# A change to a kernel

A Trainium2 kernel in Tile for eight cores. Each change is traced through the code before it is run; then its result is given, and at the end why.

## The inputs

From the reference program:

~~~python
kernel_name = 'mk_decoder_postln_d1_seqx_r4_af434f'
~~~

The reference program's inputs, by name, type and shape, before any split over the cores:

~~~text
x: bfloat16 [8, 256, 512]
ctx_512: bfloat16 [8, 256, 128]
L0_attn_w_in: bfloat16 [2048, 512]
L0_attn_w_out: bfloat16 [512, 1024]
L0_attn_conv_w: bfloat16 [1024, 1, 4]
L0_attn_conv_b: bfloat16 [1024]
L0_attn_D: bfloat16 [1024]
L0_xattn_Wq: bfloat16 [512, 512]
L0_xattn_Wkv_expand: bfloat16 [1024, 128]
L0_xattn_Wout: bfloat16 [512, 512]
L0_ffn_W_router: bfloat16 [512, 8]
L0_ffn_We_gate: bfloat16 [8, 512, 352]
L0_ffn_We_up: bfloat16 [8, 512, 352]
L0_ffn_We_down: bfloat16 [8, 352, 512]
L0_ffn_Ws_gate: bfloat16 [512, 704]
L0_ffn_Ws_up: bfloat16 [512, 704]
L0_ffn_Ws_down: bfloat16 [704, 512]
~~~

## The kernel

This version passes the check below.

~~~python
import random
from concourse.kernels.custom_comms.operand import get_peer_info
from concourse.libnrt import ArmIdentity
import concourse.bass as bass
import concourse.tile as tile
from concourse import mybir
from concourse.masks import make_identity
from concourse.libnrt import PhysicalAddress
from concourse.replica_groups import get_dma_mask_from_physical, logical_to_physical_core_id
BF = mybir.dt.bfloat16
F32 = mybir.dt.float32
ACT = mybir.ActivationFunctionType
ALU = mybir.AluOpType
AX = mybir.AxisListType
NEG = -1.0e30
EVERY = 14.8
CAP = 56
START = 11.9
SEED, ODDS = 323, 0.03
LIMIT = 0x42600000
def input_shard_spec():
    b = ("core_a", "core_b", "hbm")
    h, ab = "hbm", ("core_a", "core_b")
    return {"x": (b, None, None), "ctx_512": (b, None, None), "L0_attn_w_out": (None, b), "L0_attn_D": (b,),
            "L0_xattn_Wq": (h, ab), "L0_xattn_Wout": (h, ab), "L0_xattn_Wkv_expand": (b, None)}
def is_ap(x):
    return hasattr(x, "tensor") and hasattr(x, "free_size")
class Lane:
    def __init__(self, board, engine, kind):
        self.board, self.engine, self.kind, self.free = board, engine, kind, 0.0
    def __getattr__(self, name):
        f = getattr(self.engine, name)
        if name in ("dma_start", "remote_dma"):
            return f
        def call(*a, **k):
            aps = [x for x in list(a) + list(k.values()) if is_ap(x)]
            out = k["out"] if "out" in k else aps[0]
            self.board.note(self, name, out, [x for x in aps if x is not out], k)
            return f(*a, **k)
        return call
    def cost(self, name, out, ins, k):
        n = max(x.free_size() for x in [out] + ins)
        psum = any("PSUM" in str(x.space) for x in [out] + ins)
        half = all("bfloat16" in str(x.dtype) for x in [out] + ins)
        scal = sum(1 for x in ins if x.free_size() == 1 and n > 1)
        if self.kind == "act":
            return n / 1200.0 + (0.051 if psum else 0.093) + 0.093 * scal
        if self.kind == "pool":
            return 0.505 if k.get("op") == ALU.pow else n / 500.0 + 0.08 if name == "tensor_tensor" else n / 980.0 + 0.05
        wide = any(s == 0 for x in ins for s, c in list(x.ap)[1:] if c > 1)
        fast = half and name in ("tensor_copy", "tensor_tensor", "tensor_scalar") and not wide and not (psum and name == "tensor_tensor")
        return n / (1920.0 if fast else 960.0) + (0.12 if name == "reciprocal" else 0.065) + (0.0 if fast else 0.05) * scal
class Board:
    def __init__(self, pe):
        self.pe, self.now, self.keys, self.posted, self.ready, self.last, self.aside = pe, 0.0, {}, [], {}, 0.0, False
        self.slots, self.read, self.gate, self.count = [], {}, {}, {}
        self.turn = random.Random(SEED)
    def note(self, lane, name, out, ins, k):
        start = max([lane.free] + [self.ready.get(x.tensor.name, 0.0) for x in ins])
        lane.free = start + lane.cost(name, out, ins, k)
        self.ready[out.tensor.name] = lane.free + 0.13
        for x in ins:
            self.read[x.tensor.name] = lane.free + 0.13
        if not self.aside:
            self.last = max(self.last, lane.free + 0.13)
    def slot(self, tile):
        name = tile.tensor.name
        if len(self.slots) == 8:
            old = min(self.slots, key=lambda n: self.read.get(n, 1e9))
            self.slots.remove(old)
            self.gate[name] = self.read.get(old, 0.0)
        self.slots.append(name)
    def step(self, o, ins, cols, rows, share):
        self.now = max([self.now, self.gate.get(o.tensor.name, 0.0)] + [self.ready.get(x.tensor.name, 0.0) for x in ins])
        k = int((self.now + START) / 3.4133)
        busy = [self.count.get(k - i, 4096.0 if k - i < 4 else 0.0) > 3060 for i in (1, 2)]
        ns = 0.8333 if not busy[0] else 0.4167 if not busy[1] or k == 4 else 0.5128
        cost = max(cols, 48) * ns * 0.001 / share
        self.count[k] = self.count.get(k, 0.0) + cols * rows / 128.0
        self.now += cost
        self.ready[o.tensor.name] = self.now + 0.19
    def matmul(self, o, lhsT, rhs, **kw):
        rows = lhsT.shape[0]
        self.step(o, [lhsT, rhs], o.free_size(), rows, 4 if rows == 32 else 2 if o.shape[0] == 64 else 1)
        self.pe.matmul(o, lhsT, rhs, **kw)
    def transpose(self, o, i, ident):
        self.step(o, [i], o.free_size(), 128, 1)
        self.pe.transpose(o, i, ident)
    def post(self, key):
        self.posted.append(key)
    def at(self, *xs):
        return "side", max([x if isinstance(x, float) else self.ready.get(x.tensor.name, 0.0) for x in xs])
    def spawn(self, chain):
        self.live.append([0.0, None, chain, True])
    def run(self, *chains):
        live = self.live = [[0.0, None, c, False] for c in chains]
        while live:
            for c in live:
                if c[1] in self.keys:
                    c[0], c[1] = max(c[0], self.keys[c[1]]), None
            can = [c for c in live if c[1] is None]
            assert can, [c[1] for c in live]
            side = [c for c in can if c[3] and c[0] <= self.now]
            order = sorted(side, key=lambda c: c[0]) if side else sorted(can, key=lambda c: max(c[0], self.now))
            best = order[0]
            if len(order) > 1 and order[1][0] <= self.now and self.turn.random() < ODDS:
                best = order[1]
            if not side:
                self.now = max(self.now, best[0])
            self.last = best[0]
            try:
                y = next(best[2])
            except StopIteration:
                live.remove(best)
                y = None
            done = max(self.last, best[0] if best[3] else self.now)
            for key in self.posted:
                self.keys[key] = done
            self.posted = []
            best[3] = False
            if isinstance(y, tuple):
                if y[0] == "on":
                    best[1] = y[1]
                else:
                    best[0], best[3] = max(best[0], y[1]), y[0] == "side"
            else:
                best[0] = done if y is None else self.now + y
def kernel(tc, ins, outs):
    nc = tc.nc
    out = outs[0]
    D = nc.sync
    T = Board(nc.tensor)
    V, S, G = Lane(T, nc.vector, "dve"), Lane(T, nc.scalar, "act"), Lane(T, nc.gpsimd, "pool")
    E = mybir.EngineType
    with tc.sbuf_pool(name="w", bufs=1) as wp, tc.sbuf_pool(name="a", bufs=1) as ap_, \
            tc.sbuf_pool(name="r", bufs=4) as rp, tc.psum_pool(name="ps", bufs=8) as pp, \
            tc.manual_schedule(engines={E.PE, E.Activation, E.DVE, E.SP, E.Pool}):
        def ps(shape, dtype=F32):
            t = pp.tile(shape, dtype, name="ps", tag="ps")
            T.slot(t[:])
            return t
        def evac(o, i, key=None):
            key = key or ("evac", o.tensor.name, o.offset)
            def chain():
                yield T.at(i)
                a, v = (max(e.free, T.now) + e.cost("tensor_copy", o, [i], {}) for e in (S, V))
                if a < v:
                    S.copy(o, i)
                else:
                    V.tensor_copy(o, i)
                T.post(key)
            T.spawn(chain())
            return "on", key
        zero = wp.tile([128, 512], BF, name="zero", tag="SG")
        V.memset(zero[:], 0.0)
        idle = ps([128, 512])
        for i in range(6):
            nc.tensor.matmul(idle[:], zero[:, 0:128], zero[:], start=True, stop=True, skip_group_check=True)
        ident = wp.tile([128, 128], BF, name="ident")
        make_identity(nc, ident[:])
        x_sb = ap_.tile([128, 2, 512], BF, name="x_sb")
        D.dma_start(out=x_sb[:], in_=ins["x"][0].rearrange("(t p) c -> p t c", p=128))
        win_n = wp.tile([128, 16, 512], BF, name="win_n", tag="A")
        win_src = ins["L0_attn_w_in"].rearrange("(k p) c -> p k c", p=128)
        def load_win(q, i):
            q.dma_start(out=win_n[:, 2 * i:2 * i + 2, :], in_=win_src[:, 2 * i:2 * i + 2, :])
        load_win(S, 0)
        load_win(D, 1)
        load_win(S, 4)
        wo_s = wp.tile([128, 4, 128], BF, name="wo_s")
        D.dma_start(out=wo_s[:], in_=ins["L0_attn_w_out"].rearrange("(k p) d -> p k d", p=128))
        wq_s = wp.tile([128, 2, 128], BF, name="wq_s")
        S.dma_start(out=wq_s[:], in_=ins["L0_xattn_Wq"].rearrange("(k p) d -> p k d", p=128))
        wx_s = wp.tile([128, 2, 128], BF, name="wx_s")
        D.dma_start(out=wx_s[:], in_=ins["L0_xattn_Wout"].rearrange("(k p) d -> p k d", p=128))
        wkv_s = wp.tile([128, 128], BF, name="wkv_s")
        S.dma_start(out=wkv_s[:], in_=ins["L0_xattn_Wkv_expand"][:, :])
        for i in (5, 2, 3, 6, 7):
            load_win(D, i)
        dd = wp.tile([128, 1], BF, name="dd")
        G.dma_start(out=dd[:], in_=ins["L0_attn_D"].rearrange("(p k) -> p k", k=1), allow_slow_non_contiguous=True)
        cwr = wp.tile([8, 4 * 128], BF, name="cwr")
        G.dma_start(out=cwr[:], in_=ins["L0_attn_conv_w"].rearrange("(k p) o j -> k (p o j)", p=128))
        cbr = wp.tile([8, 128], BF, name="cbr")
        G.dma_start(out=cbr[:], in_=ins["L0_attn_conv_b"].rearrange("(k p) -> k p", p=128))
        ctx_sb = ap_.tile([128, 2, 128], BF, name="ctx_sb")
        D.dma_start(out=ctx_sb[:], in_=ins["ctx_512"][0].rearrange("(t p) c -> p t c", p=128))
        mine = wp.tile([128, 1152], BF, name="mine", tag="Q1")
        wr = wp.tile([128, 4, 8], BF, name="wr")
        D.dma_start(out=wr[:], in_=ins["L0_ffn_W_router"].rearrange("(k p) e -> p k e", p=128))
        turn = wp.tile([1, 8], BF, name="turn")
        def heavy_loads():
            D.dma_start(out=turn[:], in_=mine[0:1, 0:8])
            for o, i in heavy:
                D.dma_start(out=o, in_=i)
        heavy = []
        wsg = wp.tile([128, 4, 704], BF, name="wsg")
        heavy.append((wsg[:], ins["L0_ffn_Ws_gate"].rearrange("(k p) h -> p k h", p=128)))
        wsu = wp.tile([128, 4, 704], BF, name="wsu")
        heavy.append((wsu[:], ins["L0_ffn_Ws_up"].rearrange("(k p) h -> p k h", p=128)))
        wsd = wp.tile([128, 6, 512], BF, name="wsd")
        V.memset(wsd[0:64, 5, :], 0.0)
        heavy.append((wsd[:, 0:5, :], ins["L0_ffn_Ws_down"][0:640, :].rearrange("(k p) h -> p k h", p=128)))
        heavy.append((wsd[64:128, 5, :], ins["L0_ffn_Ws_down"][640:704, :]))
        weg = wp.tile([128, 4, 2816], BF, name="weg")
        weu = wp.tile([128, 4, 2816], BF, name="weu")
        wed = wp.tile([128, 8, 3, 512], BF, name="wed", tag="A")
        wed_src = ins["L0_ffn_We_down"]
        for e in range(8):
            heavy.append((weg[:, :, 352 * e:352 * e + 352], ins["L0_ffn_We_gate"][e].rearrange("(k p) h -> p k h", p=128)))
            heavy.append((weu[:, :, 352 * e:352 * e + 352], ins["L0_ffn_We_up"][e].rearrange("(k p) h -> p k h", p=128)))
        for i in range(2):
            es = slice(4 * i, 4 * i + 4)
            for c in range(2):
                heavy.append((wed[:, es, c, :], wed_src[es, 128 * c:128 * c + 128, :].rearrange("e p c -> p e c")))
            heavy.append((wed[32:128, es, 2, :], wed_src[es, 256:352, :].rearrange("e p c -> p e c")))
        mask = wp.tile([128, 4, 128], BF, name="mask")
        G.memset(mask[:], 0.0)
        G.affine_select(out=mask[:], in_=mask[:], compare_op=ALU.is_ge, fill=NEG, base=0, pattern=[[0, 4], [-1, 128]], channel_multiplier=1)
        tri = wp.tile([128, 128], BF, name="tri")
        G.memset(tri[:], 1.0)
        G.affine_select(out=tri[:], in_=tri[:], compare_op=ALU.is_ge, fill=0.0, base=0, pattern=[[1, 128]], channel_multiplier=-1)
        iota_f = wp.tile([128, 128], F32, name="iota_f")
        G.iota(iota_f[:], pattern=[[1, 128]], base=1, channel_multiplier=0, allow_small_or_imprecise_dtypes=True)
        iota = wp.tile([128, 64], BF, name="iota")
        mhalf = wp.tile([128, 1], F32, name="mhalf")
        V.memset(mhalf[:], -0.5)
        every = wp.tile([128, 8, 1152], BF, name="every", tag="EV")
        xT = wp.tile([128, 4, 256], BF, name="xT", tag="XT")
        p = ps([128, 4, 256], BF)
        for t in range(2):
            for c in range(4):
                T.transpose(p[:, c, 128 * t:128 * t + 128], x_sb[:, t, 128 * c:128 * c + 128], ident[:])
        V.tensor_copy(xT[:, 0:2], p[:, 0:2])
        S.copy(xT[:, 2:4], p[:, 2:4])
        def own_share():
            p = ps([128, 8, 128], BF)
            p2 = ps([128, 128], BF)
            for c in range(4):
                T.transpose(p[:, c, :], wo_s[:, c, :], ident[:])
            for c in range(2):
                T.transpose(p[:, 4 + c, :], wq_s[:, c, :], ident[:])
                T.transpose(p[:, 6 + c, :], wx_s[:, c, :], ident[:])
            T.transpose(p2[:], wkv_s[:], ident[:])
            V.tensor_scalar(mine[:, 0:512], p[:, 0:4, :].rearrange("p a b -> p (a b)"), dd[:], None, op0=ALU.mult)
            S.copy(mine[:, 512:1024], p[:, 4:8, :].rearrange("p a b -> p (a b)"))
            V.tensor_copy(mine[:, 1024:1152], p2[:])
            with tc.collective(replica_groups=[list(range(8))], shared_outs=[every[:]], sems=1) as cc:
                cc.remote_dma_broadcast_einops(every[:], mine[:], remote_sem=cc.sems[0], repeat="R p f -> S p R f")
                cc.wait_inc(cc.sems[0], 16, acquire=[every[:]])
            heavy_loads()
        cw = wp.tile([128, 4, 8], F32, name="cw")
        selb = wp.tile([8, 8, 128], BF, name="selb", tag="Q2")
        sel4 = wp.tile([128, 4, 128], BF, name="sel4")
        def taps():
            p = ps([128, 4, 8], BF)
            for j in range(4):
                T.transpose(p[:, j, :], cwr[:].rearrange("k (p j) -> k p j", j=4)[:, :, j], ident[0:8, 0:8])
            V.tensor_copy(cw[:], p[:])
            V.tensor_copy(selb[:], ident[0:8, 0:8].unsqueeze(2).broadcast_to([8, 8, 128]))
            G.tensor_copy(iota[:], iota_f[:, 0:64])
            G.tensor_copy(sel4[:, :, :], ident[:, 0:4].unsqueeze(2).broadcast_to([128, 4, 128]))
            for r in range(1, 4):
                G.tensor_copy(sel4[32 * r:32 * r + 32, :, :], ident[32 * r:32 * r + 32, 32 * r:32 * r + 4].unsqueeze(2).broadcast_to([32, 4, 128]))
        diag = wp.tile([128, 8, 4, 128], BF, name="diag", tag="DG")
        def mkdiag(dt):
            for k in range(4):
                if k == 2:
                    S.activation(diag[:, dt, k, :], ident[:], ACT.Copy, scale=cw[:, k, dt:dt + 1])
                else:
                    (V if k < 2 else G).tensor_scalar(diag[:, dt, k, :], ident[:], cw[:, k, dt:dt + 1], None, op0=ALU.mult)
        winT = wp.tile([128, 4, 2048], BF, name="winT", tag="B")
        xi = [wp.tile([128, 8, 132], BF, name="xi%d" % t, tag="XI%d" % t) for t in range(2)]
        V.memset(xi[0][:, :, 0:4], 0.0)
        hT = [ap_.tile([128, 8, 128], BF, name="hT%d" % t) for t in range(2)]
        def win_T(i):
            p = ps([128, 4, 256], BF)
            for j in range(2):
                for c in range(4):
                    T.transpose(p[:, c, 128 * j:128 * j + 128], win_n[:, 2 * i + j, 128 * c:128 * c + 128], ident[:])
            evac(winT[:, :, 256 * i:256 * i + 256], p[:], ("win", i))
        def silu(z):
            w = rp.tile([128, 512], BF, name="w", tag="w", bufs=4)
            S.activation(w[:], z, ACT.Silu)
            return w
        def win_chain():
            for n, i in enumerate((0, 1, 4, 5, 2, 3, 6, 7)):
                yield ("at", 0.8 * n + (1.6 if n > 2 else 0.0))
                win_T(i)
                if n == 2:
                    yield 0.0
                    own_share()
                    yield 0.0
                    taps()
                if n > 2:
                    for j in ((0, 1, 2), (3, 4), (5,), (6,), (7,))[n - 3]:
                        mkdiag(j)
        def mixer(t):
            ts_ = slice(128 * t, 128 * t + 128)
            sg = []
            for g in (0, 2, 1, 3):
                yield ("on", ("win", 2 * g))
                p = ps([128, 4, 128])
                for j in range(4):
                    if j == 2:
                        yield ("on", ("win", 2 * g + 1))
                    o = 512 * g + 128 * j
                    for c in range(4):
                        T.matmul(p[:, j, :], winT[:, c, o:o + 128], xT[:, c, ts_], start=(c == 0), stop=(c == 3))
                    yield 0.0
                if g < 2:
                    if t == 1 and g == 0:
                        yield ("on", ("xi", 0, 1))
                        G.tensor_copy(xi[1][:, :, 0:4], xi[0][:, :, 128:132])
                    evac(xi[t][:, 4 * g:4 * g + 4, 4:132], p[:], ("xi", t, g))
                else:
                    sg.append(silu(p[:].rearrange("p a b -> p (a b)")))
            if t == 1:
                warm = rp.tile([128, 1], F32, name="warm", bufs=1)
                S.activation(warm[:], mhalf[:], ACT.Exp)
                T.post("exp")
                for i in range(4):
                    G.memset(wed[0:32, 2 * i:2 * i + 2, 2, :], 0.0)
            for g in range(2):
                yield ("on", ("xi", t, g))
                p = ps([128, 4, 128])
                T.matmul(p[:], cbr[:], selb[:, 4 * g:4 * g + 4, :], start=True, stop=False, skip_group_check=True)
                for j in range(4):
                    for k in range(4):
                        T.matmul(p[:, j, :], diag[:, 4 * g + j, k, :], xi[t][:, 4 * g + j, 1 + k:129 + k], start=False, stop=(k == 3), skip_group_check=True)
                    yield 0.0
                def gate(g, z):
                    h = hT[t][:, 4 * g:4 * g + 4, :].rearrange("p a b -> p (a b)")
                    if t == 0:
                        sc = silu(z)
                        yield T.at(sc[:], sg[g][:])
                        V.tensor_tensor(h, sc[:], sg[g][:], op=ALU.mult)
                    else:
                        yield T.at(z, S.free)
                        th = rp.tile([128, 512], F32, name="th", tag="th", bufs=2)
                        S.activation(th[:], z, ACT.Tanh, scale=0.5)
                        yield T.at(th[:], V.free)
                        w = rp.tile([128, 512], BF, name="w", tag="w", bufs=4)
                        V.scalar_tensor_tensor(w[:], th[:], 1.0, z, op0=ALU.add, op1=ALU.mult)
                        yield T.at(w[:])
                        V.scalar_tensor_tensor(h, w[:], 0.5, sg[g][:], op0=ALU.mult, op1=ALU.mult)
                    T.post(("hT", t, g))
                T.spawn(gate(g, p[:].rearrange("p a b -> p (a b)")))
            yield 0.0
            yield ("on", ("hT", t, 0))
            yield ("at", EVERY)
            p = ps([128, 512])
            T.matmul(p[:], ident[:], x_sb[:, t, :], start=True, stop=False)
            for k in range(8):
                if k == 4:
                    yield ("on", ("hT", t, 1))
                T.matmul(p[:], hT[t][:, k, :], every[:, k, 0:512], start=False, stop=(k == 7))
            yield from layernorm_split(p[:], x1h[:, t, :], x1l[:, t, :], ("x1l", t))
        ctxT = ap_.tile([128, 256], BF, name="ctxT")
        kT = ap_.tile([128, 4, 256], BF, name="kT")
        va = ap_.tile([128, 2, 16, 33], BF, name="va")
        def ctx_kv():
            yield ("at", 7.5)
            p = ps([128, 2, 128], BF)
            for t in range(2):
                T.transpose(p[:, t, :], ctx_sb[:, t, :], ident[:])
            yield evac(ctxT[:], p[:].rearrange("p a b -> p (a b)"))
            yield ("at", EVERY)
            done = []
            for i in range(2):
                p = ps([128, 2, 256])
                for j in range(2):
                    T.matmul(p[:, j, :], every[:, 2 * i + j, 1024:1152], ctxT[:], start=True, stop=True)
                done.append(evac(kT[:, 2 * i:2 * i + 2, :], p[:]))
                yield 0.0
            V.memset(va[:, :, :, 32:33], 1.0)
            for t in range(2):
                p = ps([128, 16, 32])
                T.matmul(p[:].rearrange("p a b -> p (a b)"), ctxT[:, 128 * t:128 * t + 128], every[:, 4:8, 1024:1152], start=True, stop=True)
                done.append(evac(va[:, t, :, 0:32], p[:]))
                yield 0.0
            yield from done
            T.post("kv")
        def ln_stats(v):
            st = rp.tile([128, 6], F32, name="st")
            V.bn_stats(st[:], v)
            mv = rp.tile([128, 2], F32, name="mv")
            V.bn_aggr(mv[:], st[:])
            rs = rp.tile([128, 1], F32, name="rs")
            V.tensor_scalar(rs[:], mv[:, 1:2], 1e-5, None, op0=ALU.add)
            G.tensor_tensor(rs[:], rs[:], mhalf[:], op=ALU.pow)
            return mv, rs
        def layernorm_split(v, hi, lo, key):
            yield T.at(v)
            mv, rs = ln_stats(v)
            yield T.at(rs[:])
            V.tensor_scalar(hi, v, mv[:, 0:1], rs[:], op0=ALU.subtract, op1=ALU.mult)
            done = V.free + 0.13
            nb = rp.tile([128, 1], F32, name="nb")
            V.scalar_tensor_tensor(nb[:], mv[:, 0:1], -1.0, rs[:], op0=ALU.mult, op1=ALU.mult)
            def rest():
                yield T.at(nb[:])
                y32 = rp.tile([128, 512], F32, name="y32", bufs=2)
                S.activation(y32[:], v, ACT.Identity, bias=nb[:], scale=rs[:])
                yield T.at(y32[:])
                G.tensor_tensor(lo, y32[:], hi, op=ALU.subtract)
                T.post(key)
            T.spawn(rest())
            yield ("at", done)
        def transpose_act(dst, src):
            p = ps([128, 4, 128], BF)
            for c in range(4):
                T.transpose(p[:, c, :], src[:, 128 * c:128 * c + 128], ident[:])
            yield evac(dst, p[:])
        x1h = ap_.tile([128, 2, 512], BF, name="x1h")
        x1l = ap_.tile([128, 2, 512], BF, name="x1l")
        x1T = ap_.tile([128, 2, 4, 128], BF, name="x1T")
        x2h = ap_.tile([128, 2, 512], BF, name="x2h")
        x2l = ap_.tile([128, 2, 512], BF, name="x2l")
        x2T = ap_.tile([128, 2, 4, 128], BF, name="x2T")
        x2lT = wp.tile([128, 2, 4, 128], BF, name="x2lT", tag="XT")
        pTb = wp.tile([128, 2, 16, 128], BF, name="pTb", tag="DG")
        pTa = wp.tile([128, 16, 128], BF, name="pTa", tag="C")
        isd = 1.0 / (32.0 ** 0.5)
        def attention(t):
            nk = 128 * (t + 1)
            tp = 4 if t == 0 else 2
            yield from transpose_act(x1T[:, t], x1h[:, t, :])
            qT = rp.tile([128, 4, 128], BF, name="qT", bufs=2)
            p = ps([128, 4, 128])
            for j in range(4):
                for c in range(4):
                    T.matmul(p[:, j, :], every[:, 2 * c + j // 2, 512 + 128 * (j % 2):640 + 128 * (j % 2)], x1T[:, t, c, :], start=(c == 0), stop=(c == 3))
            on_qT = evac(qT[:], p[:])
            def masked(banks):
                for r in range(4):
                    T.matmul(banks[r][:, :, nk - 128:nk], ident[:], mask[:, 0:tp, :], start=True, stop=False, skip_group_check=True)
            if t == 0:
                yield 0.0
                banks = [ps([128, tp, nk]) for r in range(4)]
                masked(banks)
            yield on_qT
            yield ("on", "kv")
            nm = rp.tile([128, 4, 32], BF, name="nm", bufs=2)
            V.memset(nm[:], 0.0)
            for t0 in range(0, 4, tp):
                if t0 or t:
                    banks = [ps([128, tp, nk]) for r in range(4)]
                    masked(banks)
                for j in range(tp):
                    for r in range(4):
                        rr = slice(32 * r, 32 * r + 32)
                        T.matmul(banks[r][:, j, :], qT[rr, t0 + j, :], kT[rr, t0 + j, 0:nk], start=False, stop=(j == tp - 1), skip_group_check=True)
                for r in range(4):
                    yield T.at(banks[r][:], V.free)
                    V.tensor_reduce(nm[:, r, t0:t0 + tp], banks[r][:], axis=AX.X, op=ALU.max, negate=True)
                yield None if t0 + tp == 4 else 0.0
            p = ps([128, 128], BF)
            T.transpose(p[:], nm[:].rearrange("p a b -> p (a b)"), ident[:])
            nmT = rp.tile([128, 128], BF, name="nmT", bufs=2)
            on_nmT = evac(nmT[:], p[:])
            yield 0.0
            pT = [pTa[:]] if t == 0 else [pTb[:, 0], pTb[:, 1]]
            for kt in range(t + 1):
                yield 0.0
                ks = slice(128 * kt, 128 * kt + 128)
                banks = [ps([128, 4, 128]) for r in range(4)]
                for j in range(4):
                    for r in range(4):
                        rr = slice(32 * r, 32 * r + 32)
                        T.matmul(banks[r][:, j, :], kT[rr, j, ks], qT[rr, j, :], start=(j == 0), stop=False, skip_group_check=True)
                yield on_nmT
                for j in range(4):
                    for r in range(4):
                        rr = slice(32 * r, 32 * r + 32)
                        T.matmul(banks[r][:, j, :], sel4[rr, j, :], nmT[rr, :], start=False, stop=(j == 3), skip_group_check=True)
                yield ("on", "exp")
                def causal(r, pr, when):
                    yield ("side", when)
                    if max(V.free, when) + 0.4 < max(G.free, when) + 0.6:
                        V.tensor_tensor(pr, pr, tri[:].unsqueeze(1).broadcast_to([128, 4, 128]), op=ALU.mult)
                    else:
                        G.affine_select(out=pr, in_=pr, compare_op=ALU.is_ge, fill=0.0, base=0, pattern=[[0, 4], [1, 128]], channel_multiplier=-1)
                    T.post(("causal", t, r))
                for r in range(4):
                    yield T.at(banks[r][:], S.free)
                    pr = pT[kt][:, 4 * r:4 * r + 4, :]
                    S.activation(pr, banks[r][:], ACT.Exp, scale=isd)
                    if kt == t:
                        T.spawn(causal(r, pr, S.free + 0.13))
            for r in range(4):
                yield ("on", ("causal", t, r))
            po = [ps([128, 8, 33]), ps([128, 8, 33])]
            for h in [4 * j + r for i in range(2) for r in range(4) for j in (2 * i, 2 * i + 1)]:
                r, j = h % 4, h // 4
                for kt in range(t + 1):
                    T.matmul(po[h // 8][:, h % 8, :], pT[kt][:, 4 * r + j, :], va[:, kt, h, :], start=(kt == 0 and h in (0, 8)), stop=(kt == t), skip_group_check=True)
            o_n = rp.tile([128, 16, 32], BF, name="o_n", bufs=2)
            rc = rp.tile([128, 16], F32, name="rc")
            for i, q in enumerate(po):
                yield T.at(q[:])
                V.reciprocal(rc[:, 8 * i:8 * i + 8], q[:, :, 32])
                V.tensor_tensor(o_n[:, 8 * i:8 * i + 8, :], q[:, :, 0:32], rc[:, 8 * i:8 * i + 8].unsqueeze(2).broadcast_to([128, 8, 32]), op=ALU.mult)
            yield
            oT = rp.tile([128, 4, 128], BF, name="oT", bufs=2)
            yield from transpose_act(oT[:], o_n[:].rearrange("p a b -> p (a b)"))
            yield ("on", ("x1l", t))
            p = ps([128, 512])
            T.matmul(p[:], ident[:], x1h[:, t, :], start=True, stop=False)
            T.matmul(p[:], ident[:], x1l[:, t, :], start=False, stop=False)
            for c in range(4):
                T.matmul(p[:], oT[:, c, :], every[:, 2 * c:2 * c + 2, 768:1024], start=False, stop=(c == 3))
            yield from layernorm_split(p[:], x2h[:, t, :], x2l[:, t, :], ("x2l", t))
            yield from transpose_act(x2T[:, t], x2h[:, t, :])
            T.post(("x2T", t))
            yield 0.0
            yield ("on", ("x2l", t))
            yield from transpose_act(x2lT[:, t], x2l[:, t, :])
        most = rp.tile([1, 1], F32, name="most", bufs=1)
        def router(t, st):
            p = ps([128, 8])
            for c in range(4):
                T.matmul(p[:], x2T[:, t, c, :], wr[:, c, :], start=(c == 0), stop=False)
            for c in range(4):
                T.matmul(p[:], x2lT[:, t, c, :], wr[:, c, :], start=False, stop=(c == 3))
            yield T.at(p[:])
            lg = p
            m8 = rp.tile([128, 8], F32, name="m8")
            V.max(m8[:], lg[:])
            mk = rp.tile([128, 8], BF, name="mk%d" % t, bufs=1)
            V.tensor_scalar(mk[:], lg[:], m8[:, 1:2], None, op0=ALU.is_ge)
            mask_done = V.free + 0.13
            ex = rp.tile([128, 8], F32, name="ex")
            V.tensor_scalar(ex[:], lg[:], m8[:, 0:1], None, op0=ALU.subtract)
            sm = rp.tile([128, 1], F32, name="sm")
            def soft():
                yield T.at(ex[:])
                S.activation(ex[:], ex[:], ACT.Exp, accum_out=sm[:])
                T.post(("ex", t))
            T.spawn(soft())
            yield ("at", mask_done)
            p = ps([128, 8])
            T.matmul(p[:], tri[:], mk[:], start=True, stop=True)
            pos = rp.tile([128, 8], BF, name="pos%d" % t, bufs=1)
            yield T.at(p[:])
            V.tensor_tensor(pos[:], p[:], mk[:], op=ALU.mult)
            P = rp.tile([128, 8, CAP], BF, name="P", bufs=2)
            V.tensor_tensor(P[:], iota[:, 0:CAP].unsqueeze(1).broadcast_to([128, 8, CAP]), pos[:].unsqueeze(2).broadcast_to([128, 8, CAP]), op=ALU.is_equal)
            cmb = rp.tile([128, 8], BF, name="cmb%d" % t, bufs=1)
            Pc = rp.tile([128, 8, 64], BF, name="Pc", bufs=2)
            G.memset(Pc[:, :, CAP:64], 0.0)
            def weighted():
                yield ("on", ("ex", t))
                yield T.at(sm[:])
                V.reciprocal(sm[:], sm[:])
                V.scalar_tensor_tensor(cmb[:], ex[:], sm[:], mk[:], op0=ALU.mult, op1=ALU.mult)
                yield T.at(cmb[:])
                G.tensor_tensor(Pc[:, :, 0:CAP], P[:], cmb[:].unsqueeze(2).broadcast_to([128, 8, CAP]), op=ALU.mult)
                T.post(("Pc", t))
            T.spawn(weighted())
            st["P"], st["Pc"], st["mk"], st["pos"], st["cmb"] = P, Pc, mk, pos, cmb
            T.post(("P", t))
            yield 0.0
            if t == 1:
                p = ps([1, 16])
                T.matmul(p[:, 0:8], tri[:, 127:128], s0["mk"][:], start=True, stop=False, skip_group_check=True)
                T.matmul(p[:, 8:16], tri[:, 127:128], mk[:], start=False, stop=True, skip_group_check=True)
                T.aside = True
                V.tensor_reduce(most[:], p[:], axis=AX.X, op=ALU.max)
                T.aside = False
                T.post("most")
            yield
        def second_pass(acc, scr, banks):
            v, a, pe = nc.vector, nc.scalar, nc.tensor
            flat = scr[:].rearrange("p a b -> p (a b)")
            at = [0]
            def part(n):
                at[0] += n
                return flat[:, at[0] - n:at[0]]
            wg, wu, wd = part(1408), part(1408), part(1536)
            P, Pc, PcT, Xg, hr, Y = part(128), part(128), part(128), part(512), part(384), part(512)
            th, w = part(768).bitcast(F32), part(384)
            late, share = part(2).bitcast(F32), part(2).bitcast(F32)
            b0, b1 = banks
            with tc.For_i(0, 8, 1) as e:
                v.tensor_copy(wg.rearrange("p (c h) -> p c h", c=4), weg[:, :, bass.ds(e * 352, 352)])
                a.copy(wu.rearrange("p (c h) -> p c h", c=4), weu[:, :, bass.ds(e * 352, 352)])
                v.tensor_copy(wd, wed[:].rearrange("p e k c -> p (e k c)")[:, bass.ds(e * 1536, 1536)])
                for t, st in enumerate((s0, s1)):
                    v.tensor_scalar(late, st["pos"][:, bass.ds(e, 1)], float(-CAP), None, op0=ALU.add)
                    v.tensor_copy(share, st["cmb"][:, bass.ds(e, 1)])
                    v.tensor_scalar(P, iota_f[:], late, None, op0=ALU.is_equal)
                    v.tensor_scalar(Pc, P, share, None, op0=ALU.mult)
                    for c in range(4):
                        pe.matmul(b0[:, 128 * c:128 * c + 128], x2h[:, t, 128 * c:128 * c + 128], P, start=True, stop=True, skip_group_check=True)
                    a.copy(Xg, b0[:])
                    pe.transpose(b1[:, 0:64].bitcast(BF), Pc, ident[:])
                    v.tensor_copy(PcT, b1[:, 0:64].bitcast(BF))
                    for wx, p in ((wg, b0), (wu, b1)):
                        for k in range(3):
                            for c in range(4):
                                o = 352 * c + min(128 * k, 224)
                                pe.matmul(p[:, 128 * k:128 * k + 128], wx[:, o:o + 128], Xg[:, 128 * c:128 * c + 128], start=(c == 0), stop=(c == 3), skip_group_check=True)
                    a.activation(th, b0[:, 0:384], ACT.Tanh, scale=0.5)
                    v.scalar_tensor_tensor(w, th, 1.0, b0[:, 0:384], op0=ALU.add, op1=ALU.mult)
                    v.scalar_tensor_tensor(hr, w, 0.5, b1[:, 0:384], op0=ALU.mult, op1=ALU.mult)
                    for k in range(3):
                        pe.matmul(b0[:], hr[:, 128 * k:128 * k + 128], wd[:, 512 * k:512 * k + 512], start=(k == 0), stop=(k == 2), skip_group_check=True)
                    a.copy(Y, b0[:])
                    pe.matmul(acc[t][:], PcT, Y, start=False, stop=False, skip_group_check=True)
        def silu_mul(dst, pg, pu, n, key):
            def chain():
                yield T.at(pg, S.free)
                th = rp.tile([128] + n, F32, name="th", tag="th", bufs=2)
                S.activation(th[:], pg, ACT.Tanh, scale=0.5)
                yield T.at(th[:], V.free)
                w = rp.tile([128] + n, BF, name="w", tag="w", bufs=4)
                V.scalar_tensor_tensor(w[:], th[:], 1.0, pg, op0=ALU.add, op1=ALU.mult)
                yield T.at(w[:], pu)
                V.scalar_tensor_tensor(dst, w[:], 0.5, pu, op0=ALU.mult, op1=ALU.mult)
                T.post(key)
            T.spawn(chain())
        def shared(t, st):
            yield ("on", ("x2T", t))
            hs = hs_all[:, t]
            st["hs"] = hs
            for g in range(2):
                pg, pu = ps([128, 3, 128]), ps([128, 3, 128])
                for w, p in ((wsg, pg), (wsu, pu)):
                    for j in range(3):
                        o = min(128 * (3 * g + j), 576)
                        for c in range(4):
                            T.matmul(p[:, j, :], w[:, c, o:o + 128], x2T[:, t, c, :], start=(c == 0), stop=(c == 3))
                    yield 0.0
                silu_mul(hs[:, 3 * g:3 * g + 3, :].rearrange("p a b -> p (a b)"), pg[:].rearrange("p a b -> p (a b)"), pu[:].rearrange("p a b -> p (a b)"), [384], ("hs", t, g))
        def experts(t, st):
            P, Pc = st["P"], st["Pc"]
            Xg = wp.tile([128, 4, 8 * CAP], BF, name="Xg", tag="SG")
            on_Xg = []
            for c in range(4):
                p = ps([128, 8 * CAP])
                T.matmul(p[:], x2h[:, t, 128 * c:128 * c + 128], P[:].rearrange("p e s -> p (e s)"), start=True, stop=True)
                on_Xg.append(evac(Xg[:, c, :], p[:]))
                yield 0.0
            yield ("on", ("Pc", t))
            PcT = rp.tile([128, 4, 128], BF, name="PcT", bufs=2)
            yield from transpose_act(PcT[:], Pc[:].rearrange("p e s -> p (e s)"))
            yield from on_Xg
            hr = wp.tile([128, 8, 3, 64], BF, name="hr", tag="Q1")
            G.memset(hr[:, :, :, CAP:64], 0.0)
            for i in range(4):
                pg, pu = ps([128, 2, 3, CAP]), ps([128, 2, 3, CAP])
                for w, p in ((weg, pg), (weu, pu)):
                    for j in range(2):
                        e = 2 * i + j
                        yield ("at", 21.5 + 2.3 * e)
                        for k in range(3):
                            o = 352 * e + min(128 * k, 224)
                            for c in range(4):
                                T.matmul(p[:, j, k, :], w[:, c, o:o + 128], Xg[:, c, CAP * e:CAP * e + CAP], start=(c == 0), stop=(c == 3))
                f = "p a b c -> p (a b) c"
                silu_mul(hr[:, 2 * i:2 * i + 2, :, 0:CAP].rearrange(f), pg[:].rearrange(f), pu[:].rearrange(f), [6, CAP], ("hr", t, i))
                yield 0.0
            Y = wp.tile([128, 4, 512], BF, name="Y", tag="XI0")
            on_Y = []
            for i in range(4):
                yield ("on", ("hr", t, i))
                yield ("at", 42.5 if i < 2 else 46.5)
                p = ps([128, 512])
                for k in range(3):
                    for j in range(2):
                        T.matmul(p[64 * j:64 * j + 64, :], hr[:, 2 * i + j, k, :], wed[:, 2 * i + j, k, :], start=(k == 0), stop=(k == 2), skip_group_check=True)
                on_Y.append(evac(Y[:, i, :], p[:]))
                yield 0.0
            if t == 0:
                yield ("on", "most")
                tc.mark_branch_hint_location("late", 0, engines=[E.PE, E.Activation, E.DVE, E.Pool])
                for q in range(2):
                    for g in range(2):
                        yield ("on", ("hs", q, g))
                for q, st_ in enumerate((s0, s1)):
                    p = st_["acc"] = ps([128, 512])
                    T.matmul(p[:], ident[:], x2h[:, q, :], start=True, stop=False, skip_group_check=True)
                    for k in range(6):
                        T.matmul(p[:], st_["hs"][:, k, :], wsd[:, k, :], start=False, stop=False, skip_group_check=True)
                scr = wp.tile([128, 8, 1152], BF, name="scr", tag="EV")
                spare = [ps([128, 512]) for i in range(2)]
                n = nc.values_load(most[:].bitcast(mybir.dt.int32), engines=[E.PE, E.Activation, E.DVE, E.Pool, E.SP], min_val=0, max_val=0x43000000,
                                   skip_runtime_bounds_check_because="a count of at most 128 tokens as float32 bits")
                with tc.If(n > LIMIT, preferred_fallthrough_block=True, label="late"):
                    second_pass([s0["acc"], s1["acc"]], scr, spare)
                T.post("acc")
            yield ("on", "acc")
            p = st["acc"]
            for i in range(4):
                yield on_Y[i]
                T.matmul(p[:], PcT[:, i, :], Y[:, i, :], start=False, stop=(i == 3), skip_group_check=True)
            yield T.at(p[:])
            mv, rs = ln_stats(p[:])
            yield T.at(rs[:])
            y = ap_.tile([128, 512], BF, name="y%d" % t)
            V.tensor_scalar(y[:], p[:], mv[:, 0:1], rs[:], op0=ALU.subtract, op1=ALU.mult)
            st["y"] = y
            yield
        def gather_all(t, y):
            ev = wp.tile([128, 8, 512], BF, name="ev%d" % t, tag="B")
            with tc.collective(replica_groups=[list(range(8))], shared_outs=[ev[:]], sems=1, alternate_barrier_sems=t == 1) as cc:
                for arm in tc.SwitchCoreId([E.Pool, E.SP, E.Activation] if t else [E.Pool, E.SP]):
                    rank = arm.logical % 8
                    chip = [ArmIdentity(arm // 8 * 8 + i, n=512) for i in range(8)]
                    root = next(c for c in chip if c.logical == arm.logical - rank)
                    to = get_peer_info(arm.pa, root.pa)
                    cc.remote_dma(ev[:, rank, :], y[:], remote_sem=cc.sems[0], pid=to.peer_pid, routing_id=to.peer_routing_id, dma_engine_mask=to.peer_dma_mask)
                    if rank == 0:
                        cc.wait_inc(cc.sems[0], sum(get_peer_info(c.pa, root.pa).peer_dma_mask.bit_count() for c in chip), acquire=[ev[:]])
                        for r in range(0, 8, 4):
                            (S if r and t else D).dma_start(out=out[r:r + 4, 128 * t:128 * t + 128, :].rearrange("r p c -> p r c"), in_=ev[:, r:r + 4, :])
        hs_all = wp.tile([128, 2, 6, 128], BF, name="hs", tag="Q2")
        s0, s1 = {}, {}
        def front(t, st):
            yield from mixer(t)
            yield from attention(t)
            yield from router(t, st)
        def back(t, st):
            yield ("on", ("P", t))
            yield from experts(t, st)
            if t == 0:
                gather_all(0, st["y"])
        T.run(win_chain(), front(0, s0), ctx_kv(), front(1, s1), shared(0, s0), back(0, s0), shared(1, s1), back(1, s1))
        gather_all(1, s1["y"])
~~~

## The check

Each version is built for the chip and then run in the instruction-level simulator with its race detector on. The run must end, and the outputs must be finite and agree with the reference within bounds. A version can fail by a data race, a semaphore race, a deadlock, NaN or inf, wrong values, a read of memory that it has not written, or a refusal by the build. The simulator fills memory that was never written with NaN and refuses most reads of bytes that still belong to an earlier tile. Tile gives a tile its slot at its first write; tiles of one tag take their slots in the order in which the code first writes them, while other ready work may be reordered; a deadlock over slots is found when the kernel is built.

## Change 1, to the kernel above

~~~diff
--- before.py
+++ after.py
@@ -710,7 +710,7 @@
                     chip = [ArmIdentity(arm // 8 * 8 + i, n=512) for i in range(8)]
                     root = next(c for c in chip if c.logical == arm.logical - rank)
                     to = get_peer_info(arm.pa, root.pa)
-                    cc.remote_dma(ev[:, rank, :], y[:], remote_sem=cc.sems[0], pid=to.peer_pid, routing_id=to.peer_routing_id, dma_engine_mask=to.peer_dma_mask)
+                    cc.remote_dma(ev[:, rank, 0:256], y[:, 0:256], remote_sem=cc.sems[0], pid=to.peer_pid, routing_id=to.peer_routing_id, dma_engine_mask=to.peer_dma_mask)
                     if rank == 0:
                         cc.wait_inc(cc.sems[0], sum(get_peer_info(c.pa, root.pa).peer_dma_mask.bit_count() for c in chip), acquire=[ev[:]])
                         for r in range(0, 8, 4):
~~~

### Trace

1. The diff has one hunk, in `gather_all`. The source of `cc.remote_dma` shrinks from `y[:]`, [128, 512] BF, to `y[:, 0:256]`; the destination shrinks from `ev[:, rank, :]` to `ev[:, rank, 0:256]`. The semaphore `cc.sems[0]`, the peer ids, the engine mask, the `wait_inc` count, `acquire=[ev[:]]` and the two output `dma_start` calls per `t` are unaltered. Pool tag "B" and the shape [128, 8, 512] of `ev` are unaltered.

2. Legality of the new operands. `y[:, 0:256]` is 128 partitions by 256 bf16, which is 512 bytes per partition, contiguous, starting at offset 0 of the tile. `ev[:, rank, 0:256]` is also 128 by 256, starting at byte `rank * 1024` in the row: rank 0 at 0, rank 3 at 3072, rank 7 at 7168. Both sides have equal shapes and dtypes, and dim 0 has 128 partitions on each side. No cast arises. The pair is in SBUF on both ends, so no PSUM access appears. Nothing here gives the build a shape mismatch.

3. Does the semaphore count still come out? The wait is `sum(get_peer_info(c.pa, root.pa).peer_dma_mask.bit_count() for c in chip)`, counted from the mask bits of each sender, not from bytes. The outermost dim stays at 128, and `dma_engine_mask=to.peer_dma_mask` is the same as before. Each of the eight cores still sends once, so the root's semaphore still receives the same number of increments. The wait is met, and no hang comes from the count.

4. Which bytes of `ev` are written? For core rank r, the write covers columns 0 to 255 of `ev[:, r, :]` on the root. Rank 0 writes 0..255 of block 0, rank 3 writes 0..255 of block 3, rank 7 writes 0..255 of block 7. Columns 256..511 of all eight blocks receive nothing from this DMA. Is there another writer under the name `ev`? `ev = wp.tile([128, 8, 512], BF, name="ev%d" % t, tag="B")` is followed only by the collective; no memset and no copy touches it. So half of the tile has no writer.

5. Who reads those columns? The root runs `(S if r and t else D).dma_start(out=out[r:r + 4, 128 * t:128 * t + 128, :]..., in_=ev[:, r:r + 4, :])` for r = 0 and r = 4. Each reads 4 blocks of 512 columns, with 256 to 511 included. So the first such DMA, at t = 0 and r = 0, reads bytes that no `ev0` write covers.

6. What lies in these bytes? Tag "B" has `bufs=1` and was first used by `winT = wp.tile([128, 4, 2048], BF, name="winT", tag="B")`, 16384 bytes per partition. `ev` is 8 * 512 * 2 = 8192 bytes per partition, so it lies over the first half of the slot. `winT` was written in full by the eight `win_T` evacuations: for each c, columns 256*i to 256*i+255 for i = 0..7. The first 8192 bytes are therefore `winT[:, 0:2, :]`, finite bf16 numbers from the weights. The bytes at `ev0[:, 0, 256:512]` are thus not fresh memory; they hold another tile's data.

7. Does the simulator treat that as stale, or does it read finite numbers? The check states that it refuses a read of bytes that still belong to an earlier tile. `shared_outs=[ev[:]]` and `acquire=[ev[:]]` name the whole tile, so the question is whether these hand over ownership of all bytes to `ev`. They tell the scheduler that remote cores write the tile and that the wait orders later readers. The actual writes to memory remain the remote ones, to columns 0..255. Whether the declaration alone would mark the bytes as belonging to `ev` is not shown in the printed lines. If it did, the read would deliver `winT` weights and the outputs' columns 256..511 would be finite and wrong; if not, the read is refused first.

8. Races: the shrunken write touches a subset of the old destination, and the shrunken read of `y` a subset of the old source, which `V.tensor_scalar(y[:], ...)` writes in full. No new pair of accesses becomes unordered. At t = 1, `ev1` takes the same slot after `ev0`; its columns 256..511 meet the same lack of a writer, later than t = 0.

9. Weighing: a correct output is excluded, since half of every row block never travels. The first event on every schedule is the root's r = 0 store at t = 0, reading bytes of the tag "B" slot that `ev0` never wrote and that `winT` left. The stated rule of the simulator points to a refused read; wrong values remain the second candidate, should the acquire claim the whole tile. The forecast is a read of another tile's data.

Verdict before the run: it reads memory that it has not written, or goes out of bounds (chance of passing: 2 in 100).

### Result

The version read memory that it had not written, or went out of bounds.

~~~text
concourse.bass_interp.WorkerFailure: Worker process crashed during simulation: 1 (exit code 1)
Worker 1 raised RuntimeError: Attempt to read data for sbuf tensor ev0_1851 (id: 148) accessed memory that's potentially conflicting with
- winT_190 (line 272, id: 38)
~~~

## Why change 1 failed

Another version passed the same check. Against the failing version:

~~~diff
--- before.py
+++ after.py
@@ -699,22 +699,27 @@
             mv, rs = ln_stats(p[:])
             yield T.at(rs[:])
             y = ap_.tile([128, 512], BF, name="y%d" % t)
-            V.tensor_scalar(y[:], p[:], mv[:, 0:1], rs[:], op0=ALU.subtract, op1=ALU.mult)
+            for c in range(0, 512, 256 if t else 512):
+                c = slice(c, c + (256 if t else 512))
+                V.tensor_scalar(y[:, c], p[:, c], mv[:, 0:1], rs[:], op0=ALU.subtract, op1=ALU.mult)
             st["y"] = y
             yield
-        def gather_all(t, y):
+        def gather(t, y, cuts):
             ev = wp.tile([128, 8, 512], BF, name="ev%d" % t, tag="B")
-            with tc.collective(replica_groups=[list(range(8))], shared_outs=[ev[:]], sems=1, alternate_barrier_sems=t == 1) as cc:
+            parts = list(zip(cuts, cuts[1:]))
+            with tc.collective(replica_groups=[list(range(8))], shared_outs=[ev[:]], sems=len(parts), alternate_barrier_sems=t == 1) as cc:
                 for arm in tc.SwitchCoreId([E.Pool, E.SP, E.Activation] if t else [E.Pool, E.SP]):
                     rank = arm.logical % 8
                     chip = [ArmIdentity(arm // 8 * 8 + i, n=512) for i in range(8)]
                     root = next(c for c in chip if c.logical == arm.logical - rank)
                     to = get_peer_info(arm.pa, root.pa)
-                    cc.remote_dma(ev[:, rank, 0:256], y[:, 0:256], remote_sem=cc.sems[0], pid=to.peer_pid, routing_id=to.peer_routing_id, dma_engine_mask=to.peer_dma_mask)
+                    for (lo, hi), sem in zip(parts, cc.sems):
+                        cc.remote_dma(ev[:, rank, lo:hi], y[:, lo:hi], remote_sem=sem, pid=to.peer_pid, routing_id=to.peer_routing_id, dma_engine_mask=to.peer_dma_mask)
                     if rank == 0:
-                        cc.wait_inc(cc.sems[0], sum(get_peer_info(c.pa, root.pa).peer_dma_mask.bit_count() for c in chip), acquire=[ev[:]])
-                        for r in range(0, 8, 4):
-                            (S if r and t else D).dma_start(out=out[r:r + 4, 128 * t:128 * t + 128, :].rearrange("r p c -> p r c"), in_=ev[:, r:r + 4, :])
+                        total = sum(get_peer_info(c.pa, root.pa).peer_dma_mask.bit_count() for c in chip)
+                        for i, ((lo, hi), sem) in enumerate(zip(parts, cc.sems)):
+                            cc.wait_inc(sem, total, acquire=[ev[:, :, lo:hi]])
+                            (S if i else D).dma_start(out=out[:, 128 * t:128 * t + 128, lo:hi].rearrange("r p c -> p r c"), in_=ev[:, :, lo:hi])
         hs_all = wp.tile([128, 2, 6, 128], BF, name="hs", tag="Q2")
         s0, s1 = {}, {}
         def front(t, st):
@@ -725,6 +730,6 @@
             yield ("on", ("P", t))
             yield from experts(t, st)
             if t == 0:
-                gather_all(0, st["y"])
+                gather(0, st["y"], [0, 512])
         T.run(win_chain(), front(0, s0), ctx_kv(), front(1, s1), shared(0, s0), back(0, s0), shared(1, s1), back(1, s1))
-        gather_all(1, s1["y"])
+        gather(1, s1["y"], [0, 256, 512])
~~~

The send `cc.remote_dma(ev[:, rank, 0:256], y[:, 0:256], ...)` fills only columns 0 to 255 of each rank's block of `ev`. The root's stores still read `in_=ev[:, r:r + 4, :]`, all 512 columns. No other line writes columns 256 to 511. `ev` takes tag "B", whose earlier tile is `winT`; block r, columns 256 to 511, lies over bytes 1024r+512 to 1024r+1023, which `winT` filled. The checker's rule, that a read must not touch bytes still belonging to an earlier tile, refuses the read, and the message names `ev0_1851` against `winT_190`. The semaphore does not prevent this: `wait_inc` executes nothing itself and makes the later reads of `ev` wait for the count, which the half-size sends still reach. Naming the whole tile in `acquire=` did not make the unsent bytes its own.

The passing version cures this. `cc.remote_dma(ev[:, rank, lo:hi], y[:, lo:hi], ...)` runs over `parts`: 0 to 512 for t = 0, and 0 to 256 plus 256 to 512 for t = 1. Each store reads the same `lo:hi` that its own semaphore covers.

A chip would give wrong outputs too: by the code, columns 256 to 511 of the output would come from leftover bytes, never from `y` (not run).

The trace in hindsight. Right, and by the true cause. Steps 4 to 6 decided it: the send covers 256 of 512 columns, no other writer of `ev` exists, and tag "B" last held `winT`. The byte counts hold on recount: 8192 for `ev`, 16384 for `winT`, whose first 8192 are its blocks 0 and 1.



Step 7 left open whether `shared_outs=[ev[:]]` and `acquire=[ev[:]]` would hand all bytes to `ev`; the printed lines do not show it. The result settles it: they do not, and the read is refused before any comparison of values. The message confirms `ev0` as the first failure, as steps 5 and 8 had it. The passing version has no unsent columns for either `t`.

To carry over. When a change narrows a remote send into a reused slot, compare the columns sent with the columns the receiver later reads; a reached semaphore count and an `acquire=` over the whole tile do not show that every byte arrived.
